# A change to a kernel

A Trainium2 kernel in raw Bass. Each change is traced through the code before it is run; then its result is given, and at the end why.

## The inputs

From the reference program:

~~~python
kernel_name = 'mk_gps_d2_gnn_r32_e562d3'
~~~

The reference program's inputs, by name, type and shape:

~~~text
x: float32 [625, 256]
src: int32 [20000]
dst: int32 [20000]
L0_gnn_W_l: float32 [256, 256]
L0_gnn_W_r: float32 [256, 256]
L0_gnn_att: float32 [4, 64]
L0_gnn_bias: float32 [256]
L0_gnn_gamma: float32 [256]
L0_gnn_beta: float32 [256]
L0_mix_ln1_g: float32 [256]
L0_mix_ln1_b: float32 [256]
L0_mix_Wx: float32 [256, 256]
L0_mix_bx: float32 [256]
L0_mix_Wq: float32 [32, 4]
L0_mix_Wk: float32 [32, 4]
L0_mix_Wv: float32 [32, 32]
L0_mix_Wo: float32 [256, 256]
L0_mix_bo: float32 [256]
L0_mix_ln2_g: float32 [256]
L0_mix_ln2_b: float32 [256]
L0_mix_W1: float32 [256, 1024]
L0_mix_b1: float32 [1024]
L0_mix_W2: float32 [1024, 256]
L0_mix_b2: float32 [256]
L0_ffn_gate_w: float32 [256, 16]
L0_ffn_gate_b: float32 [16]
L0_ffn_w1: float32 [16, 256, 512]
L0_ffn_w2: float32 [16, 256, 512]
L0_ffn_w3: float32 [16, 512, 256]
L1_gnn_Wq: float32 [256, 256]
L1_gnn_bq: float32 [256]
L1_gnn_Wk: float32 [256, 256]
L1_gnn_bk: float32 [256]
L1_gnn_Wv: float32 [256, 256]
L1_gnn_bv: float32 [256]
L1_gnn_Wskip: float32 [256, 256]
L1_gnn_bskip: float32 [256]
L1_gnn_Wgate: float32 [1, 768]
L1_gnn_bgate: float32 [1]
L1_gnn_ln_w: float32 [256]
L1_gnn_ln_b: float32 [256]
L1_gnn_prelu_a: float32 []
L1_mix_kln_weight: float32 [8, 1, 32]
L1_mix_kln_bias: float32 [8, 1, 32]
L1_mix_vln_weight: float32 [8, 1, 32]
L1_mix_vln_bias: float32 [8, 1, 32]
L1_ffn_ln1_w: float32 [256]
L1_ffn_ln2_w: float32 [256]
L1_ffn_wq: float32 [256, 256]
L1_ffn_wk: float32 [128, 256]
L1_ffn_wv: float32 [128, 256]
L1_ffn_wo: float32 [256, 256]
L1_ffn_router_w: float32 [8, 256]
L1_ffn_w1: float32 [8, 682, 256]
L1_ffn_w2: float32 [8, 256, 682]
L1_ffn_w3: float32 [8, 682, 256]
~~~

## The kernel

This version passes the check below. Parts that the changes do not touch are left out, as marked.

~~~python
from contextlib import ExitStack
import numpy as np
import concourse.bass as bass
from concourse import mybir
ALU = mybir.AluOpType
ACT = mybir.ActivationFunctionType
AX = mybir.AxisListType
F32 = mybir.dt.float32
BF16 = mybir.dt.bfloat16
F32R = mybir.dt.float32r
FP16 = mybir.dt.float16
I32 = mybir.dt.int32
U32 = mybir.dt.uint32
N, D, E = 625, 256, 20000
P, T = 125, 5
K2 = D // 128
CHUNKS = [(0, 375, (0, 1, 2)), (375, 250, (3, 4))]
H = 4
HD = D // H
EC = E // P
G = 5
NG = EC // G
NBLK = 8
DH = D // NBLK
KR = 4
FF = 4 * D
NE0, HID0 = 16, 512
NE1, HID1 = 8, 682
BIG = 1e30
OH = N + 1
BANKS = 8
SINGLE = 6
LOWEST = -3e38
VW = 96
LATE = SINGLE + 2
ONEHOTS = (2, 1, 1)
BEHIND = LATE - sum(ONEHOTS)
assert BEHIND % 2 == 0 and len(ONEHOTS) == LATE - 5
EDGE_LINKS = 3
ROUNDS = [(0, 2), (2, 2), (4, 1)]
NODE_TILES = [(0, 1), (2, 3, 4), ()]
assert (NG - LATE) % 4 == 0 and LATE % 4 == 0 and NG - LATE > 8
VECS = [["att", "g_bias", "g_gamma", "g_beta", "ln1_g", "ln1_b", "bo", "ln2_g", "ln2_b", "b2"],
        ["bv", "bskip", "wg_skip", "wg_rst", "wg_diff", "ln_w", "ln_b", "kln_w", "kln_b", "vln_w", "vln_b",
         "rms1", "rms2"]]
V_GATEB = len(VECS[0]) * D
V_SIZE0 = V_GATEB + NE0
V_BGATE = len(VECS[1]) * D
V_PRELU = V_BGATE + 1
V_SIZE = V_PRELU + 1
FB_BX, FB_B1, FB_BQ, FB_BK, FB_SIZE = 0, 2, 10, 12, 14
WCOLS = [[("lr", 512), ("wx", 256), ("wo", 256), ("w1", FF), ("gate0", NE0)],
         [("gq", 256), ("gk", 256), ("gvs", 512), ("aq", 256), ("aqr", 256), ("ak", 256), ("akr", 256), ("av", 128),
          ("ao", 256), ("gate1", NE1)]]
WOFF, W_SIZES = {}, []
# ... lines 56 to 61 left out
SLOTS = 128
# ... lines 63 to 69 left out
def after(eng, sem, value):
    if not (isinstance(value, int) and value <= 0):
        eng.wait_ge(sem, value)
def block_steps(eng, nblk, step):
    for b in range(3):
        step(b, b % 2)
    pairs = (nblk - 3 - 4) // 2
    with eng.Fori(0, pairs) as i:
        step(i * 2 + 3, 1)
        step(i * 2 + 4, 0)
    for b in range(3 + 2 * pairs, nblk):
        step(b, b % 2)
def scores_written(which, g, j, b):
    if isinstance(g, int) and g < SINGLE:
        return 16 * (g * G + j) * (1 - which)
    odd = (b + j) % 2
    before = 16 * SINGLE * G * (1 - which) + 8 * (j - SINGLE * G + odd * (1 - 2 * which))
    return g * (8 * G) + before
class Chain:
    def __init__(self, eng, sem, base=0):
        self.eng, self.sem, self.base, self.n = eng, sem, base, 0
    def note(self, ins):
        self.n += 1
        return ins.then_inc(self.sem, 1)
    def fence(self):
        self.eng.wait_ge(self.sem, self.base + self.n)
    def link(self, ins):
        self.note(ins)
        self.fence()
ARENA = 18436
def build(nc, x_in, src_in, dst_in, dst_cols_in, vec0_in, vec1_in, fb_in, w0_in, w1_in, w2_in, mixw_in, exp0_in, exp0o_in,
          exp1_in, exp1o_in, exp1r_in, rope_in, out):
    ctx = ExitStack()
    with ctx:
        sems = {}
        def sem(name):
            if name not in sems:
                sems[name] = ctx.enter_context(nc.semaphore(name))
            return sems[name]
        def sb(name, shape, dt=F32):
            return ctx.enter_context(nc.sbuf_tensor(name, shape, dt))
        xl_tab = nc.dram_tensor("xl_tab", [N, D], F32).ap()
        xr_tab = nc.dram_tensor("xr_tab", [N, D], F32).ap()
        row_tab = [nc.dram_tensor(f"row_tab{i}", [N, D], F32).ap() for i in range(2)]
        slot_y = nc.dram_tensor("slot_y", [NBLK0 * SLOTS, D], F32).ap()
        pair_scores = [nc.dram_tensor(f"pair_scores{i}", [N * N, H], F32).ap() for i in range(2)]
# ... lines 116 to 149 left out
        before = sb("before", [P, P], BF16)
# ... lines 151 to 168 left out
        with nc.sbuf_tensor("arena", [128, ARENA], F32) as arena:
            pass
        late_pads = [sb("late_pad0", [128, G * D])]
        late_hi = sb("late_hi", [128, T, D], F32R)
# ... lines 173 to 179 left out
        at += 2 * G * OH
        ohT, xr_hi, xr_lo = late_ohT[0:P], late_hi[0:P], late_lo[0:P]
        dst_row = fc[0:P, :, :].rearrange("p k n -> p (k n)").bitcast(I32).rearrange("p (s n) -> p s n", s=2)
        xr_parts = [xr_hi, xr_lo]
        w2 = arena[:, at:at + FF // 128 * D].rearrange("p (k n) -> p k n", n=D)
        at += FF // 128 * D
# ... lines 186 to 217 left out
        banks = [ctx.enter_context(nc.psum_tensor(f"bank{b}", [128, 512], F32)) for b in range(BANKS)]
# ... lines 219 to 224 left out
        def V(layer, name):
            i = VECS[layer].index(name) * D
            return vec[:, i:i + D].unsqueeze(1).to_broadcast([P, T, D])
        def Vt(layer, name, width=D):
            i = VECS[layer].index(name) * D
            return vec[:, i:i + width]
        def W(name, k):
            o, c = WOFF[name]
            return wres[:, k, o:o + c]
        def got(eng, name):
            b, n, _ = ticket[name if isinstance(name, tuple) else (name,)]
            eng.wait_ge(full[b], n)
            return banks[b], free[b]
        def read_out(eng, *key):
            last = {}
            for name, (b, _, n) in ticket.items():
                if name[:len(key)] == key:
                    last[b] = max(last.get(b, 0), n)
            assert last, key
            for b, n in last.items():
                eng.wait_ge(free[b], n)
        def halves(k, off, w):
            return [(slice(q * HD, (q + 1) * HD), fq[q * HD:(q + 1) * HD, k, q, off:off + w]) for q in range(2)]
# ... lines 248 to 250 left out
        def chunks_upto(ns):
            found = []
            for c, (off, w, tiles) in enumerate(CHUNKS):
                tiles = [t for t in tiles if t < ns]
                if tiles:
                    found.append((c, off, len(tiles) * P, tiles))
            return found
        def runs(tiles):
            found = []
            for i, (m, rows) in enumerate(tiles):
                if found and found[-1][3] == rows:
                    found[-1][2] += 1
                else:
                    found.append([i, m, 1, rows])
            return found
        block = ctx.enter_context(nc.Block())
        @block.tensor
        def _(pe):
            def group(name):
                b = ring["at"] % ring["n"]
                ring["at"] += 1
                return bank_for(name, b)
            def bank_for(name, b):
                if uses[b]:
                    pe.wait_ge(free[b], uses[b])
                uses[b] += 1
                fulls[b] += 1
                ticket[name if isinstance(name, tuple) else (name,)] = (b, fulls[b], uses[b])
                return banks[b], full[b]
            def all_free():
                for b in range(BANKS):
                    pe.wait_ge(free[b], uses[b])
            def to_fm(name, src):
                for k in range(K2):
                    for c, (off, w, tiles) in enumerate(CHUNKS):
                        bank, done = group((name, k, c))
                        for t in tiles:
                            mm = pe.transpose(bank[:, t * P - off:t * P - off + P],
                                              src[:, t, k * 128:(k + 1) * 128], ident[0:P, 0:P])
                        mm.then_inc(done, 1)
            def linear_tm(name, f, rhs, width, ks=K2):
                for t in range(T):
                    bank, done = group((name, t))
                    for k in range(ks):
                        mm = pe.matmul(bank[0:P, 0:width], f[:, k, t * P:(t + 1) * P], rhs(k),
                                       start=(k == 0), stop=(k == ks - 1))
                    mm.then_inc(done, 1)
            def linear_fm(name, f, weights, m_tiles, ks=K2):
                for m in range(m_tiles):
                    for c, (off, w, _) in enumerate(CHUNKS):
                        bank, done = group((name, m, c))
                        for k in range(ks):
                            mm = pe.matmul(bank[:, 0:w], W(weights, k)[:, m * 128:(m + 1) * 128],
                                           f[:, k, off:off + w], start=(k == 0), stop=(k == ks - 1))
                        mm.then_inc(done, 1)
# ... lines 306 to 352 left out
                    pe.matmul(bank[:, 0:w], kvbd[:, m * 128:(m + 1) * 128], fd[0:32, 1, off:off + w],
                              start=True, stop=True).then_inc(done, 1)
            read_out(pe, "qkv")
            linear_tm("attn", fb_, lambda k: W("wo", k), D)
            pe.wait_ge(sem("h2"), 1)
            to_fm("h2T", ta)
            read_out(pe, "h2T")
            linear_fm("m1", fb_, "w1", FF // 128)
            read_out(pe, "m1")
            pe.wait_ge(sem("w2_in"), 16)
            linear_tm("m2", mlp, lambda k: w2[:, k, :], D, ks=FF // 128)
            REST = N - 512
            all_free()
            pe.wait_ge(sem("zero16"), 1)
            def zeros(first):
                for m in range(T):
                    pe.matmul(banks[m][0:P, 0:512], zero16[0:1, 0:P], zero16[0:1, 0:512], start=first, stop=not first,
                              skip_group_check=True)
                pe.matmul(banks[5][0:P, 0:4 * REST], zero16[0:1, 0:P], zero16[0:1, 0:4 * REST], start=first,
                          stop=not first, skip_group_check=True)
                return pe.matmul(banks[6][0:P, 0:REST], zero16[0:1, 0:P], zero16[0:1, 0:REST], start=first,
                                 stop=not first, skip_group_check=True)
            zeros(True)
            def count(s, columns):
                for j in columns:
                    for m in range(T):
                        lhsT = oh[:, s, 1, j, m * P:(m + 1) * P]
                        pe.matmul(banks[m][0:P, 0:512], lhsT, oh[:, s, 0, j, 0:512], start=False, stop=False,
                                  skip_group_check=True)
                        rest = banks[5][0:P, m * REST:(m + 1) * REST] if m < 4 else banks[6][0:P, 0:REST]
                        mm = pe.matmul(rest, lhsT, oh[:, s, 0, j, 512:N], start=False, stop=False,
                                       skip_group_check=True)
                return mm
            def count_group(g, s):
                pe.wait_ge(sem("onehot"), g + 1)
                count(s, range(G)).then_inc(sem("onehot_used"), 1)
            with pe.Fori(0, (LATE - BEHIND) // 2) as i:
                for s in range(2):
                    count_group(i * 2 + s, s)
            def late_group(g, b):
                s = b % 2
                pe.wait_ge(sem("onehotT"), g - (LATE - 1))
                for r, (first, n) in enumerate(ROUNDS):
                    after(pe, sem("xr_read"), g * len(ROUNDS) + (r - LATE * len(ROUNDS)))
                    for j in range(n):
                        for part in range(2):
                            for t in range(T):
                                mm = pe.matmul(banks[7][0:P, j * D:(j + 1) * D],
                                               ohT[:, s, t, (first + j) * P:(first + j + 1) * P],
                                               xr_parts[part][:, t, :], start=(part == 0 and t == 0),
                                               stop=(part == 1 and t == T - 1))
                    mm.then_inc(sem("xr_made"), 1)
                    if r == 0:
                        pe.wait_ge(sem("onehot"), g + (1 - BEHIND))
                    mm = count(s, range(first, first + n))
                mm.then_inc(sem("onehot_used"), 1)
            for b in range(4):
                late_group(LATE + b, b)
            with pe.Fori(LATE // 4 + 1, NG // 4) as i:
                for b in range(4):
                    late_group(i * 4 + b, b)
            for g in range(NG - BEHIND, NG):
                count_group(g, g % 2)
            zeros(False).then_inc(sem("counted"), 1)
            pe.wait_ge(sem("counts_out"), 1)
            def attend(name, scores, v_rows, tiles_of):
                ring["n"] = 6
                def turn(i):
                    pe.wait_ge(sem(name + "_prob"), i + 1)
                    for c, off, w, tiles in chunks_upto(tiles_of(steps[i][0])):
                        bank, done = group((name, "pT", i, c))
                        for t in tiles:
                            mm = pe.transpose(bank[0:P, t * P - off:t * P - off + P],
                                              prob[:, i % 3, t * P:(t + 1) * P], ident[0:P, 0:P])
                        mm.then_inc(done, 1)
                def sum_v(i):
                    m, h = steps[i]
                    b = 6 + m % 2
                    if h == 0 and uses[b]:
                        pe.wait_ge(free[b], uses[b])
                    read_out(pe, name, "pT", i)
                    for t in range(tiles_of(m)):
                        mm = pe.matmul(banks[b][0:P, h * 128:h * 128 + VW], probT[:, i % 3, t * P:(t + 1) * P],
                                       v_rows(t, h), start=(t == 0), stop=(t == tiles_of(m) - 1))
                    mm.then_inc(sem(name + "_sum"), 1)
                    if h == H - 1:
                        uses[b] += 1
                        ticket[(name, "agg", m)] = (b, 0, uses[b])
                if scores:
                    scores(0, *steps[0])
                for i in range(len(steps) + 3):
                    if i + 1 < len(steps) and scores:
                        scores(i + 1, *steps[i + 1])
                    if 2 <= i < len(steps) + 2:
                        turn(i - 2)
                    if i >= 3:
                        sum_v(i - 3)
                ring["n"] = BANKS
            attend("l0", None, lambda t, h: xlr[:, t, h * HD:h * HD + VW], all_tiles)
            def experts(name, nblk, units, w_in, w_out, n_out):
                nu = len(units)
                def row_nodes(b, s):
                    pe.wait_ge(sem(name + "_sel"), b + 1)
                    after(pe, sem(name + "_ids"), b)
                    for q in range(2 * T):
                        mm = pe.matmul(banks[7][:, 0:2], sel[:, s, q, :], node_id[:, q % T, :], start=(q == 0),
                                       stop=(q == 2 * T - 1))
                    mm.then_inc(sem(name + "_nodes"), 1)
                def turn_rows(b, s):
                    pe.wait_ge(sem(f"{name}_xs{s}"), (b - s) * 8 + 16)
                    after(pe, sem(name + "_xsT"), b)
                    for k in range(K2):
                        mm = pe.transpose(banks[0][:, k * 128:(k + 1) * 128], xs[:, s, k * 128:(k + 1) * 128],
                                          ident[:, :])
                    mm.then_inc(sem(name + "_turned"), 1)
# ... lines 468 to 480 left out
                def output(b, s):
                    pe.wait_ge(sem(name + f"_wout{s}"), ((b - s) * 8 + 16) * n_out)
                    pe.wait_ge(sem(name + "_mul"), b * nu + nu)
                    after(pe, sem(name + "_ycopied"), b - 1)
                    flat = [x for tiles in units for x in tiles]
                    for m, rows in flat:
                        mm = pe.matmul(banks[5 + s][:, 0:D], hid[0:rows, s, m, :], w_out(s, m), start=(m == 0),
                                       stop=(m == len(flat) - 1))
                    mm.then_inc(sem(name + "_out"), 1)
                def step(b, s):
                    if not (isinstance(b, int) and b + 2 >= nblk):
                        row_nodes(b + 2, s)
                    if not (isinstance(b, int) and b + 1 >= nblk):
                        turn_rows(b + 1, 1 - s)
                    hidden(b, s)
                    if not (isinstance(b, int) and b == 0):
                        output(b - 1, 1 - s)
# ... lines 498 to 503 left out
            def ranks(name, ne):
                pe.wait_ge(sem(name + "_picked"), 1)
                for what, m in (("rank", before), ("total", ones16)):
                    bank, done = group((name, what))
                    pe.matmul(bank[0:P, 0:T * NE0], m[:, :], pick16[:, :, :].rearrange("p t e -> p (t e)"),
                              start=True, stop=True).then_inc(done, 1)
# ... lines 510 to 527 left out
            def l1_scores(i, m, h):
                k = h // 2
                for c, (off, w, _) in enumerate(CHUNKS):
                    bank, done = group(("l1", "s", i, c))
                    pe.matmul(bank[0:P, 0:w], fc[:, k, m * P:(m + 1) * P], fq[:, k, h % 2, off:off + w],
                              start=True, stop=True).then_inc(done, 1)
# ... lines 534 to 557 left out
            def l2_scores(i, m, h):
                g = h // 2
                for c, off, w, _ in chunks_upto(m + 1):
                    bank, done = group(("l2", "s", i, c))
                    pe.matmul(bank[0:P, 0:w], fq[:, g, h % 2, m * P:(m + 1) * P], fc[:, g, off:off + w],
                              start=True, stop=True).then_inc(done, 1)
# ... lines 564 to 577 left out
        def _(dve):
            own = Chain(dve, sem("dve_own"))
            v = nc.vector
            def inverse_root(dst, src, times, plus):
                n = dst.shape[1]
                val, bits, sq = root[:, 0, 0:n], root[:, 1, 0:n], root[:, 2, 0:n]
                own.link(v.tensor_scalar(val, src, times, plus, ALU.mult, ALU.add))
                own.link(v.tensor_scalar(bits.bitcast(I32), val.bitcast(I32), 1, None, ALU.logical_shift_right))
                own.link(v.tensor_scalar(dst.bitcast(I32), bits.bitcast(I32), -1.0, float(0x5F3759DF), ALU.mult,
                                         ALU.add))
                for _ in range(3):
                    own.link(v.tensor_tensor(sq, dst, dst, ALU.mult))
                    own.link(v.scalar_tensor_tensor(sq, sq, -0.5, val, ALU.mult, ALU.mult))
                    own.link(v.scalar_tensor_tensor(dst, sq, 1.5, dst, ALU.add, ALU.mult))
            def layernorm(src, dst, eps, done, stats_of=range(T)):
                for t in stats_of:
                    own.note(v.bn_stats(stats[:, t, :], src[:, t, :]))
                own.fence()
                for t in range(T):
                    own.note(v.bn_aggr(mv[:, t, :], stats[:, t, :]))
                own.fence()
                inverse_root(rstd[:, :], mv[:, :, 1], 1.0, eps)
                for t in range(T):
                    v.tensor_scalar(dst[:, t, :], src[:, t, :], mv[:, t, 0:1], rstd[:, t:t + 1], ALU.subtract,
                                    ALU.mult).then_inc(done[0], 1)
                dve.wait_ge(done[0], done[1])
            def affine(dst, layer, g, b, done):
                own.link(v.tensor_tensor(dst[:, :, :], dst[:, :, :], V(layer, g), ALU.mult))
                v.tensor_tensor(dst[:, :, :], dst[:, :, :], V(layer, b), ALU.add).then_inc(done, 1)
            def rmsnorm(src, dst, weight, junk, done):
                for t in range(T):
                    own.note(v.tensor_tensor_reduce(junk[:, t, :], src[:, t, :], src[:, t, :], 1.0 / D, 0.0, ALU.mult,
                                                    ALU.add, rsum[:, t:t + 1]))
                own.fence()
                inverse_root(rstd[:, :], rsum[:, :], 1.0, 1e-6)
                for t in range(T):
                    ins = v.scalar_tensor_tensor(dst[:, t, :], src[:, t, :], rstd[:, t:t + 1], Vt(1, weight), ALU.mult,
                                                 ALU.mult)
                ins.then_inc(done, 1)
            def from_fm(name, dst):
                for c, (off, w, _) in enumerate(CHUNKS):
                    bank, freed = got(dve, (name, 1, c))
                    v.tensor_copy(dst[:, 1, off:off + w], bank[:, 0:w]).then_inc(freed, 1)
            def copy_indices(g, b):
                for w, a in enumerate((srci, dsti, celli)):
                    ins = v.tensor_copy(idx_ring[:, b % 4, w, :], a[:, bass.ds(g * G, G)])
                ins.then_inc(sem("indices"), 1)
            def score_group(g, b, ch):
                s = b % 2
                dve.wait_ge(sem(f"gathered{s}"), (g - s) * (G * 16) + 2 * G * 16)
                zl, zr = gat[:, s, 0, :], gat[:, s, 1, :]
                ch.link(v.tensor_tensor(zl, zl, zr, ALU.add))
                finish_scores(g, b, ch, zr)
            def finish_scores(g, b, ch, zr):
# ... lines 632 to 640 left out
                v.tensor_reduce(sc_ring[:, s, :, :].rearrange("p g h -> p (g h)"),
                                zl.rearrange("p (a c) -> p a c", c=HD), AX.X, ALU.add).then_inc(sem("scored"), 1)
                if not (static and g + 2 >= NG):
                    copy_indices(g + 2, b + 2)
            def onehots(g, b):
                s = b % 2
                after(dve, sem("onehot_used"), g - 1)
                onehot_columns(g, s, range(G)).then_inc(sem("onehot"), 1)
            def onehot_columns(g, s, columns):
                for j in columns:
                    for w, a in enumerate((srcf, dstf)):
                        ins = v.tensor_scalar(oh[:, s, w, j, :], iota_n[:, :], a[:, bass.ds(g * G + j, 1)], None,
                                              ALU.is_equal)
                return ins
            def onehots_by_node(g, b, tiles):
                s = b % 2
                if 0 in tiles:
                    dve.wait_ge(sem(f"dst_row{s}"), g * 8 + (16 - 8 * (LATE + s)))
                    after(dve, sem("xr_made"), g * len(ROUNDS) - len(ROUNDS) * (LATE + 1))
                for t in tiles:
                    ins = v.tensor_scalar(ohT[:, s, t, :], dst_row[:, s, :], node_f[:, t:t + 1], None, ALU.is_equal)
                if T - 1 in tiles:
                    ins.then_inc(sem("onehotT"), 1)
            def late_group(g, b, ch):
                s = b % 2
                more = not (isinstance(g, int) and g + 1 >= NG)
                dve.wait_ge(sem(f"late{s}"), g * (8 * G) + (16 * G - 8 * G * (LATE + s)))
                for r, (first, n) in enumerate(ROUNDS):
                    dve.wait_ge(sem("xr_made"), g * len(ROUNDS) + (r + 1 - LATE * len(ROUNDS)))
                    zl = gat[:, s, 0, first * D:(first + n) * D]
                    v.tensor_tensor(zl, zl, banks[7][0:P, 0:n * D], ALU.add).then_inc(sem("xr_read"), 1)
                    if r == 0:
                        dve.wait_ge(sem("onehot_used"), g - BEHIND)
                    ins = onehot_columns(g + (1 - BEHIND), 1 - s, range(first, first + n))
                    if r == len(ROUNDS) - 1:
                        ins.then_inc(sem("onehot"), 1)
                    if more:
                        onehots_by_node(g + 1, b + 1, NODE_TILES[r])
                dve.wait_ge(sem("xr_read"), g * len(ROUNDS) + (1 - LATE) * len(ROUNDS))
                finish_scores(g, b, ch, tc[:, :, :].rearrange("p t d -> p (t d)"))
            early = Chain(dve, sem("edge_own"))
            def score_early(*groups):
                for g in groups:
                    score_group(g, g, early)
# ... lines 685 to 712 left out
            for t in range(T):
# ... lines 714 to 716 left out
                v.tensor_copy(td[:, t, :].rearrange("p (h c) -> p h c", h=NBLK), qv[:, :, KR:KR + DH])\
                    .then_inc(freed, 1)
            score_early(0)
            for c, (off, w, _) in enumerate(CHUNKS):
                bank, freed = got(dve, ("kT", c))
                v.tensor_copy(fd[0:32, 0, off:off + w], bank[0:32, 0:w]).then_inc(freed, 1)
            read_out(dve, "kT")
            own.link(v.tensor_reduce(kstat[:, 0:1], fd[0:32, 0, :], AX.X, ALU.max))
            v.tensor_scalar(kstat[:, 1:2], kstat[:, 0:1], -1.0, None, ALU.mult).then_inc(sem("kmax"), 1)
            own.fence()
            q4 = te[:, :, 0:32].rearrange("p t (h r) -> p t h r", h=NBLK)
            qst = hstat[:, 0, :].rearrange("p (t h) -> p t h", t=T)
            qsu = hstat[:, 1, :].rearrange("p (t h) -> p t h", t=T)
            def spread(a):
                return a.unsqueeze(3).to_broadcast([P, T, NBLK, KR])
            own.link(v.tensor_reduce(qst, q4, AX.X, ALU.max))
            v.tensor_tensor(q4, q4, spread(qst), ALU.subtract).then_inc(sem("qshift"), 1)
            dve.wait_ge(sem("kexp"), 1)
            own.link(v.reciprocal(kstat[:, 0:1], kstat[:, 2:3]))
            v.tensor_scalar(fd[0:32, 0, :], fd[0:32, 0, :], kstat[:, 0:1], None, ALU.mult).then_inc(sem("ksoft"), 1)
            dve.wait_ge(sem("qexp"), 1)
            own.link(v.tensor_reduce(qst, q4, AX.X, ALU.add))
            own.link(v.reciprocal(qsu, qst))
            v.tensor_tensor(q4, q4, spread(qsu), ALU.mult).then_inc(sem("qsoft"), 1)
            score_early(1)
            bank, freed = got(dve, "kN")
            v.tensor_copy(te[:, :, 32:64], bank[0:P, 0:160].rearrange("p (t r) -> p t r", t=T))\
                .then_inc(freed, 1)
            for c, (off, w, _) in enumerate(CHUNKS):
                bank, freed = got(dve, ("qT", c))
                v.tensor_copy(fd[0:32, 1, off:off + w], bank[0:32, 0:w]).then_inc(freed, 1)
            bank, freed = got(dve, "kv")
            dve.wait_ge(sem("blocks"), 1)
            v.tensor_tensor(kvbd[:, :], bank[0:32, 0:D], block4[:, :], ALU.mult)\
                .then_inc(freed, 1)
            for c, (off, w, _) in enumerate(CHUNKS):
                bank, freed = got(dve, ("qkv", 1, c))
                v.tensor_copy(fb_[:, 1, off:off + w], bank[:, 0:w]).then_inc(freed, 1)
            for t in range(T):
                bank, freed = got(dve, ("attn", t))
                v.tensor_tensor(tb[:, t, :], bank[0:P, 0:D], tb[:, t, :], ALU.add).then_inc(freed, 1)
            read_out(dve, "attn")
            score_early(2)
            layernorm(tb, ta, 1e-5, (sem("ln"), 2 * T))
            affine(ta, 0, "ln2_g", "ln2_b", sem("h2"))
            own.link(v.tensor_tensor(tb[:, :, :], tb[:, :, :], V(0, "b2"), ALU.add))
            from_fm("h2T", fb_)
            score_early(3, 4)
            for t in range(T):
                bank, freed = got(dve, ("m2", t))
                v.tensor_tensor(tb[:, t, :], bank[0:P, 0:D], tb[:, t, :], ALU.add).then_inc(freed, 1)
            read_out(dve, "m2")
            dve.wait_ge(sem("iotas"), 5)
            own.link(v.tensor_tensor(x[:, :, :], x[:, :, :], tb[:, :, :], ALU.add))
            o = 0
            for g, n in zip(range(5, LATE), ONEHOTS):
                for _ in range(n):
                    onehots(o, o % 2)
                    o += 1
                score_early(g)
            xr = xlr[:, :, D:2 * D]
            own.link(v.tensor_copy(xr_hi, xr))
            own.link(v.tensor_tensor(xr_lo, xr, xr_hi.bitcast(F32), ALU.subtract))
            onehots(LATE - BEHIND, 0)
            onehots_by_node(LATE, 0, range(T))
            late0 = LATE * EDGE_LINKS
            per = EDGE_LINKS - 1
            ch = Chain(dve, sem("edge_own"), late0)
            for b in range(4):
                late_group(LATE + b, b, ch)
            with dve.Fori(LATE // 4 + 1, NG // 4 - 1) as i:
                ch = Chain(dve, sem("edge_own"), i * (4 * per) + (late0 - LATE * per))
                for b in range(4):
                    late_group(i * 4 + b, b, ch)
            ch = Chain(dve, sem("edge_own"), late0 + (NG - 4 - LATE) * per)
            for b in range(4):
                late_group(NG - 4 + b, b, ch)
            for g in range(NG - BEHIND + 1, NG):
                onehots(g, g % 2)
            def merge_scores(m):
                dve.wait_ge(sem(f"sdense{m % 2}"), 32 * (m // 2 + 1))
                both = sdense[:, m % 2, :, :, :].rearrange("p w n h -> p w (n h)")
                own.link(v.tensor_tensor(both[:, 0, :], both[:, 0, :], both[:, 1, :], ALU.max))
            merge_scores(0)
            REST = N - 512
            dve.wait_ge(sem("counted"), 1)
            for w in range(2):
                dve.wait_ge(sem(f"blank{w}"), T * 16)
            for m in range(T):
                own.note(v.tensor_copy(cnt[:, m, 0:512], banks[m][0:P, :]))
            own.note(v.tensor_copy(cnt[:, 0:4, 512:N], banks[5][0:P, 0:4 * REST].rearrange("p (m n) -> p m n", m=4)))
            v.tensor_copy(cnt[:, 4, 512:N], banks[6][0:P, 0:REST]).then_inc(sem("counts_out"), 1)
            own.fence()
            dve.wait_ge(sem("counts_out"), 1)
            own.link(v.tensor_scalar(nmask[:, :, :], cnt[:, :, :], 0.0, -BIG, ALU.is_equal, ALU.mult))
            def attend(name, take_scores, tiles_of, weigh, guard, dst, beside=None):
                def maxima(i):
                    m, h = steps[i]
                    if not weigh and i >= 3:
                        dve.wait_ge(sem(name + "_prob"), i - 2)
                    take_scores(i, m, h)
                    v.tensor_scalar(rneg[:, i:i + 1], rmx[:, i:i + 1], -1.0, None, ALU.mult)\
                        .then_inc(sem(name + "_max"), 1)
                def weights(i):
                    if not weigh:
                        return
                    m, h = steps[i]
                    dve.wait_ge(sem(name + "_exp"), i + 1)
                    if i >= 3:
                        read_out(dve, name, "pT", i - 3)
                    v.tensor_tensor_reduce(prob[:, i % 3, :], expd[:, i % 3, :], cnt[:, m, :], 1.0, 0.0, ALU.mult,
                                           ALU.add, rden[:, i:i + 1]).then_inc(sem(name + "_prob"), 1)
                def normalize(m):
                    cols = slice(m * H, (m + 1) * H)
                    dve.wait_ge(sem(name + "_prob"), (m + 1) * H)
                    own.link(guard(rrec[:, cols], rden[:, cols]))
                    own.link(v.reciprocal(rrec[:, cols], rrec[:, cols]))
                    dve.wait_ge(sem(name + "_sum"), (m + 1) * H)
                    b = 6 + m % 2
                    v.tensor_tensor(dst[:, m, :].rearrange("p (h c) -> p h c", h=H),
                                    banks[b][0:P, :].rearrange("p (h c) -> p h c", h=H)[:, :, 0:HD],
# ... lines 838 to 853 left out
            def l0_take(i, m, h):
                if h == 0 and m > 0:
                    merge_scores(m)
                v.tensor_tensor_reduce(masked[:, i % 3, :], sdense[:, m % 2, 0, :, h], nmask[:, m, :], 1.0, LOWEST,
                                       ALU.add, ALU.max, rmx[:, i:i + 1]).then_inc(sem("l0_taken"), 1)
                dve.wait_ge(sem("l0_taken"), i + 1)
            def from_banks(name, mask, scale, tiles_of):
                def take(i, m, h):
                    parts = chunks_upto(tiles_of(m))
                    for c, off, w, _ in parts:
                        bank, freed = got(dve, (name, "s", i, c))
                        v.tensor_tensor_reduce(
                            masked[:, i % 3, off:off + w], bank[0:P, 0:w], mask(m, off, w), scale, -3e38,
                            ALU.add, ALU.max, (rmx if c == 0 else rmx_a)[:, i:i + 1]).then_inc(freed, 1)
                    read_out(dve, name, "s", i)
                    if len(parts) == 2:
                        own.link(v.tensor_tensor(rmx[:, i:i + 1], rmx[:, i:i + 1], rmx_a[:, i:i + 1], ALU.max))
                return take
# ... lines 872 to 882 left out
            def route(name, gate_name, ne, nblk, bias, eps):
# ... lines 884 to 892 left out
                own.link(v.tensor_reduce(rmax[:, :], lg[:, :, 0:ne], AX.X, ALU.max))
                v.tensor_tensor(lg[:, :, 0:ne], lg[:, :, 0:ne], wide(rmax), ALU.subtract)\
                    .then_inc(sem(gate_name + "_sh"), 1)
                dve.wait_ge(sem(gate_name + "_exp"), 1)
# ... lines 897 to 949 left out
            def experts(name, nblk, units, then):
                nu = len(units)
                def select(b, s):
                    after(dve, sem(name + "_nodes"), b - 1)
                    after(dve, sem(name + "_shift"), b)
                    v.tensor_tensor(sel[:, s, :, :], iota_s[:, :].unsqueeze(1).to_broadcast([P, 2 * T, SLOTS]),
                                    slot_rel[:, :].unsqueeze(2).to_broadcast([P, 2 * T, SLOTS]), ALU.is_equal)\
                        .then_inc(sem(name + "_sel"), 1)
                    dve.wait_ge(sem(name + "_sel"), b + 1)
                    v.tensor_scalar(slot_rel[:, :], slot_rel[:, :], float(SLOTS), None, ALU.subtract)\
                        .then_inc(sem(name + "_shift"), 1)
                def node_ids(b, s):
                    dve.wait_ge(sem(name + "_nodes"), b + 1)
                    after(dve, sem(name + "_turned"), b - 1)
                    v.tensor_copy(ids[:, s, :], banks[7][:, 0:1]).then_inc(sem(name + "_ids"), 1)
# ... lines 965 to 981 left out
                def copy_y(b, s):
                    dve.wait_ge(sem(name + "_out"), b + 1)
                    if not (isinstance(b, int) and b < 2):
                        dve.wait_ge(sem(f"{name}_stored{s}"), (b - s) * 8)
                    v.tensor_copy(ys[:, s, :], banks[5 + s][:, 0:D]).then_inc(sem(name + "_ycopied"), 1)
# ... lines 987 to 1023 left out
            def gate_parts(t):
                skip = xlr[:, t, D:2 * D]
                own.link(v.tensor_tensor(ta[:, t, :], skip, te[:, t, :], ALU.subtract))
                for j, (a, w) in enumerate(((skip, "wg_skip"), (te[:, t, :], "wg_rst"), (ta[:, t, :], "wg_diff"))):
                    own.note(v.tensor_tensor_reduce(tb[:, t, :], a, Vt(1, w), 1.0, 0.0, ALU.mult, ALU.add,
                                                    gpart[:, j, t:t + 1]))
                    own.fence()
            def beside_l1(i):
                if i == 0:
                    own.link(v.tensor_reduce(hstat[:, 0, :], heads(xn), AX.X, ALU.add))
                elif i == 1:
                    own.link(v.tensor_scalar(hstat[:, 0, :], hstat[:, 0, :], 1.0 / DH, None, ALU.mult))
                    own.link(v.tensor_tensor(heads(td), heads(xn), hb(0), ALU.subtract))
                elif i == 2:
                    own.link(v.tensor_tensor(tc[:, :, :], td[:, :, :], td[:, :, :], ALU.mult))
# ... lines 1039 to 1124 left out
            def from_fm(name, dst):
                for c, (off, w, _) in enumerate(CHUNKS):
                    bank, freed = got(act, (name, 0, c))
                    a.activation(dst[:, 0, off:off + w], bank[:, 0:w], ACT.Copy).then_inc(freed, 1)
            def biased(name, f, bias, func=ACT.Identity, tiles=(0,)):
                for m in tiles:
                    for c, (off, w, _) in enumerate(CHUNKS):
                        bank, freed = got(act, (name, m, c))
                        a.activation(f[:, m, off:off + w], bank[:, 0:w], func, bias=fbias[:, bias + m:bias + m + 1])\
                            .then_inc(freed, 1)
# ... lines 1135 to 1162 left out
                def turned_out(i):
                    if i >= 3:
                        act.wait_ge(sem(name + "_sum"), i - 2)
                    for c, off, w, _ in chunks_upto(tiles_of(steps[i][0])):
                        bank, freed = got(act, (name, "pT", i, c))
                        a.activation(probT[:, i % 3, off:off + w], bank[0:P, 0:w], ACT.Copy).then_inc(freed, 1)
# ... lines 1169 to 1173 left out
            def shares(name, ne):
                act.wait_ge(sem(name + "_sh"), 1)
                a.activation(pr[:, :, 0:ne], lg[:, :, 0:ne], ACT.Exp).then_inc(sem(name + "_exp"), 1)
            def experts(name, nblk, units):
                nu = len(units)
                def copy_turned(b, s):
                    act.wait_ge(sem(name + "_turned"), b + 1)
                    after(act, sem(name + "_hid"), (b - 1) * nu)
                    a.activation(xsT[:, s, :, :], banks[0][:, 0:2 * SLOTS].rearrange("p (k n) -> p k n", k=K2),
                                 ACT.Copy).then_inc(sem(name + "_xsT"), 1)
                def store(b, s):
                    act.wait_ge(sem(name + "_ycopied"), b + 1)
                    act.dma_start(slot_y[bass.ds(b * SLOTS, SLOTS), :], ys[:, s, :])\
                        .then_inc(sem(f"{name}_stored{s}"), 16)
# ... lines 1188 to 1230 left out
        def _(pool):
# ... lines 1232 to 1271 left out
            def gather(g, b, j):
                late = not isinstance(g, int) or g >= LATE
                for w, tab in enumerate((xl_tab,) if late else (xl_tab, xr_tab)):
                    p.indirect_dma_start(
                        out=gat[:, b % 2, w, j * D:(j + 1) * D], out_offset=None, in_=tab,
                        in_offset=bass.IndirectOffsetOnAxis(ap=idx_ring[:, b % 4, w, j:j + 1], axis=0))\
                        .then_inc(sem(f"late{b % 2}" if late else f"gathered{b % 2}"), 16)
            def scatter(g, b, j):
                static = isinstance(g, int)
                which = 0 if static and g < SINGLE else (b + j) % 2
                after(pool, sem(f"scattered{which}"), scores_written(which, g, j, b))
                pool.sem_inc(sem("pool_turn"), 1)
                p.indirect_dma_start(
                    out=pair_scores[which], in_=sc_ring[:, b % 2, j, :], in_offset=None,
                    out_offset=bass.IndirectOffsetOnAxis(ap=idx_ring[:, b % 4, 2, j:j + 1], axis=0))\
                    .then_inc(sem(f"scattered{which}"), 16)
            def turn(g, b):
                pool.wait_ge(sem("indices"), g + 1)
                pool.wait_ge(sem("scored"), g - 1)
                pool.sem_inc(sem("pool_turn"), 1)
                for j in range(G):
                    gather(g, b, j)
                    scatter(g - 2, b - 2, j)
# ... lines 1295 to 1308 left out
            for g in (NG - 2, NG - 1):
                pool.wait_ge(sem("scored"), g + 1)
                for j in range(G):
                    scatter(g, g, j)
            for w in range(2):
                pool.wait_ge(sem(f"scattered{w}"), scores_written(w, NG, 0, NG))
            def choices(name, tab, nblk):
                def gather_rows(b, s):
                    pool.wait_ge(sem(name + "_ids"), b + 1)
                    after(pool, sem(name + "_turned"), b - 1)
                    pool.sem_inc(sem("pool_turn"), 1)
                    p.indirect_dma_start(out=xs[:, s, :], out_offset=None, in_=tab,
                                         in_offset=bass.IndirectOffsetOnAxis(ap=ids[:, s, :], axis=0))\
                        .then_inc(sem(f"{name}_xs{s}"), 16)
                pool.wait_ge(sem(name + "_tab"), 16)
                block_steps(pool, nblk, gather_rows)
                for s in range(2):
                    pool.wait_ge(sem(f"{name}_stored{s}"), 16 * ((nblk + 1 - s) // 2))
                for t in range(T):
                    for j in range(2):
                        p.indirect_dma_start(out=yg[:, j, t, :], out_offset=None, in_=slot_y,
                                             in_offset=bass.IndirectOffsetOnAxis(ap=sloti[:, j, t:t + 1], axis=0))\
                            .then_inc(sem(f"back{t}"), 16)
            choices("e0", row_tab[0], NBLK0)
            pool.wait_ge(sem("e0_added"), 2 * T)
            for q in range(2):
                p.memset(fq[(1 - q) * HD:(2 - q) * HD, :, q, :], 0.0).then_inc(sem("fq_zeros"), 1)
            choices("e1", row_tab[1], NBLK1)
        @block.sync
        def _(sp):
            sp.dma_start(x[:, :, :], x_in.rearrange("(t p) d -> p t d", p=P)).then_inc(sem("x_in"), 16)
            n_lr = WOFF["lr"][1]
            sp.dma_start(wres[:, :, 0:n_lr], w0_in[:, :, 0:n_lr]).then_inc(sem("wlr_in"), 16)
            sp.dma_start(srci[:, :], src_in).then_inc(sem("edges_in"), 16)
            sp.dma_start(dsti[:, :], dst_in).then_inc(sem("edges_in"), 16)
            sp.dma_start(vec[:, 0:V_SIZE0], vec0_in.partition_broadcast(P)).then_inc(sem("vec0_in"), 16)
            sp.dma_start(fbias[:, :], fb_in).then_inc(sem("fb_in"), 16)
            sp.dma_start(wres[:, :, n_lr:W_SIZES[0]], w0_in[:, :, n_lr:]).then_inc(sem("w0_in"), 16)
            sp.wait_ge(sem("mixw0"), 1)
            for q in range(4):
                rows = slice(32 * q, 32 * q + 32)
                sp.dma_start(mixw[rows, q, :], mixw_in[:, 0:KR + DH]).then_inc(sem("mixw_in"), 16)
                for k in range(K2):
                    at = (4 * k + q) * KR
                    sp.dma_start(mixk[rows, k, at:at + KR], mixw_in[:, KR + DH:]).then_inc(sem("mixw_in"), 16)
            cells = [t.rearrange("(m p n) h -> m p (n h)", m=T, p=P) for t in pair_scores]
            def blank_cells(w, tiles):
                for m in tiles:
                    sp.dma_start(cells[w][m], cnt[:, 0:4, :].rearrange("p m n -> p (m n)"))\
                        .then_inc(sem(f"blank{w}"), 16)
            sp.wait_ge(sem("blank"), 1)
            blank_cells(0, range(3))
            read_out(sp, "lr")
            for w, tab in enumerate((xl_tab, xr_tab)):
                sp.dma_start(tab.rearrange("(t p) d -> p t d", p=P), xlr[:, :, w * D:(w + 1) * D])\
                    .then_inc(sem("tables"), 16)
            blank_cells(0, range(3, T))
            sp.dma_start(w2, w2_in).then_inc(sem("w2_in"), 16)
            sp.wait_ge(sem("h2"), 1)
            blank_cells(1, range(T))
            rows = dst_cols_in.rearrange("(g c) p -> g (c p)", c=G)
            def dst_rows(g, s):
                after(sp, sem("onehotT"), g - (LATE + 1))
                sp.dma_start(dst_row[:, s, :], rows[bass.ds(g, 1), :].rearrange("a n -> (a n)").partition_broadcast(P))\
                    .then_inc(sem(f"dst_row{s}"), 16)
            dst_rows(LATE, 0)
            dst_rows(LATE + 1, 1)
            with sp.Fori(LATE // 2 + 1, NG // 2) as i:
                for s in range(2):
                    dst_rows(i * 2 + s, s)
            for w in range(2):
                sp.wait_ge(sem(f"scattered{w}"), scores_written(w, NG, 0, NG))
            for m in range(T):
                if m == 1:
                    sp.wait_ge(sem("counts_out"), 1)
                if m >= 2:
                    sp.wait_ge(sem("l0_taken"), (m - 1) * H)
                for w in range(2):
                    sp.dma_start(sdense[:, m % 2, w, :, :].rearrange("p n h -> p (n h)"), cells[w][m])\
                        .then_inc(sem(f"sdense{m % 2}"), 16)
            def expert_weights(name, nblk, nu, w_in, w_outs):
                def owned(b, *weights):
                    owner = sp.value_load(bown_i[0:1, bass.ds(b, 1)], min_val=0, max_val=w_in.shape[0] - 1)
                    return [w[bass.ds(owner, 1)].rearrange("e p n -> (e p) n") for w in weights]
                def load_out(b, s):
                    parts = owned(b, *w_outs)
                    after(sp, sem(name + "_out"), b - 1)
                    for part, slot in zip(parts, (exo, exo_r)):
                        sp.dma_start(slot[0:part.shape[0], s, 0:part.shape[1]], part)\
                            .then_inc(sem(f"{name}_wout{s}"), 16)
                def load(b, s):
                    w, = owned(b, w_in)
                    after(sp, sem(name + "_hid"), (b - 1) * nu)
                    sp.dma_start(exw[:, s, 0:w.shape[1]], w).then_inc(sem(f"{name}_in{s}"), 16)
                    if not (isinstance(b, int) and b == 0):
                        load_out(b - 1, 1 - s)
                sp.wait_ge(sem(name + "_owners"), 1)
                block_steps(sp, nblk, load)
                load_out(nblk - 1, (nblk - 1) % 2)
            def store_rows(name, tab, src):
                sp.dma_start(tab.rearrange("(t p) d -> p t d", p=P), src[:, :, :]).then_inc(sem(name + "_tab"), 16)
            sp.wait_ge(sem("xn1"), T)
            store_rows("e0", row_tab[0], xn)
            expert_weights("e0", NBLK0, 1, exp0_in, [exp0o_in])
            sp.wait_ge(sem("e0_slots"), 1)
            sp.dma_start(wres[:, :, 0:W_SIZES[1]], w1_in).then_inc(sem("w1_in"), 16)
            sp.dma_start(vec[:, 0:V_SIZE], vec1_in.partition_broadcast(P)).then_inc(sem("vec1_in"), 16)
            sp.wait_ge(sem("e0_added"), 2 * T)
            sp.dma_start(rope, rope_in).then_inc(sem("rope_in"), 16)
            read_out(sp, "l2", "agg")
            sp.wait_ge(sem("flat"), 1)
            store_rows("e1", row_tab[1], ta)
            expert_weights("e1", NBLK1, 2, exp1_in, [exp1o_in, exp1r_in])
            for t in range(T):
                sp.wait_ge(sem("e1_added"), 2 * t + 2)
                sp.dma_start(out[t * P:(t + 1) * P, :], x[:, t, :]).then_inc(sem("out"), 16)
            sp.wait_ge(sem("out"), T * 16)
def kernel(**inputs):
    import concourse.bacc as bacc
    from concourse.bass_utils import run_bass_kernel_spmd
    a = {k: np.asarray(v) for k, v in inputs.items()}
    def halves(*ws):
        w = np.concatenate(ws, axis=-1)
        return w.reshape(K2, 128, w.shape[-1]).transpose(1, 0, 2)
    def columns(v):
        return v.reshape(-1, 128).T
# ... lines 1435 to 1448 left out
    rope = np.stack([np.tile(np.cos(emb).T, (2, 1)), np.tile((np.sin(emb) * sign).T, (2, 1))], axis=1)
    def expert(win, wgate, wout, rows):
        n_exp, _, hidden = win.shape
        w_in = np.concatenate([w.reshape(n_exp, K2, 128, hidden).transpose(0, 2, 1, 3).reshape(n_exp, 128, -1)
                               for w in (win, wgate)], axis=2)
        main = hidden // rows * rows
        w_out = wout[:, :main].reshape(n_exp, -1, rows, D).transpose(0, 2, 1, 3).reshape(n_exp, rows, -1)
        return w_in, w_out, wout[:, main:]
# ... lines 1457 to 1482 left out
    for name, v in arrays.items():
        v = np.ascontiguousarray(v)
        in_map[f"in_{name}"] = v
        args.append(nc.dram_tensor(f"in_{name}", v.shape, mybir.dt.from_np(v.dtype), kind="ExternalInput").ap())
    args.append(nc.dram_tensor("out_x", (N, D), F32, kind="ExternalOutput").ap())
# ... lines 1488 to 1490 left out
~~~

## The check

Each version is built for the chip and then run in the instruction-level simulator with its race detector on. The run must end, and the outputs must be finite and agree with the reference within bounds. A version can fail by a data race, a semaphore race, a deadlock, NaN or inf, wrong values, a read of memory that it has not written, or a refusal by the build. The simulator fills memory that was never written with NaN and refuses most reads of bytes that still belong to an earlier tile.

## Change 1, to the kernel above

~~~diff
--- before.py
+++ after.py
@@ -406,6 +406,7 @@
                         pe.wait_ge(sem("onehot"), g + (1 - BEHIND))
                     mm = count(s, range(first, first + n))
                 mm.then_inc(sem("onehot_used"), 1)
+            pe.wait_ge(sem("xr_parts"), 1)
             for b in range(4):
                 late_group(LATE + b, b)
             with pe.Fori(LATE // 4 + 1, NG // 4) as i:
@@ -773,12 +774,14 @@
                 for _ in range(n):
                     onehots(o, o % 2)
                     o += 1
-                score_early(g)
+                if g < LATE - 1:
+                    score_early(g)
             xr = xlr[:, :, D:2 * D]
+            onehots_by_node(LATE, 0, range(T))
             own.link(v.tensor_copy(xr_hi, xr))
-            own.link(v.tensor_tensor(xr_lo, xr, xr_hi.bitcast(F32), ALU.subtract))
-            onehots(LATE - BEHIND, 0)
-            onehots_by_node(LATE, 0, range(T))
+            onehots(o, o % 2)
+            score_early(LATE - 1)
+            v.tensor_tensor(xr_lo, xr, xr_hi.bitcast(F32), ALU.subtract).then_inc(sem("xr_parts"), 1)
             late0 = LATE * EDGE_LINKS
             per = EDGE_LINKS - 1
             ch = Chain(dve, sem("edge_own"), late0)
@@ -1364,13 +1367,15 @@
                     .then_inc(sem("tables"), 16)
             blank_cells(0, range(3, T))
             sp.dma_start(w2, w2_in).then_inc(sem("w2_in"), 16)
-            sp.wait_ge(sem("h2"), 1)
-            blank_cells(1, range(T))
             rows = dst_cols_in.rearrange("(g c) p -> g (c p)", c=G)
             def dst_rows(g, s):
                 after(sp, sem("onehotT"), g - (LATE + 1))
                 sp.dma_start(dst_row[:, s, :], rows[bass.ds(g, 1), :].rearrange("a n -> (a n)").partition_broadcast(P))\
                     .then_inc(sem(f"dst_row{s}"), 16)
+            for m in range(T):
+                sp.wait_ge(sem("scored"), m + 1)
+                blank_cells(1, [m])
+            sp.wait_ge(sem("h2"), 1)
             dst_rows(LATE, 0)
             dst_rows(LATE + 1, 1)
             with sp.Fori(LATE // 2 + 1, NG // 2) as i:
~~~

### Trace

1. The hunks in order.
 - PE: adds `pe.wait_ge(sem("xr_parts"), 1)` after the `late_group` definition and before the first late groups. New semaphore `xr_parts`.
 - DVE: `score_early(7)` leaves the loop. The new order is `onehots_by_node(8, 0, ...)` (ohT slot 0), `xr_hi` copy, `onehots(o, o % 2)`, `score_early(7)`, then `xr_lo` with an increment of `xr_parts` in place of a link on `dve_own`.
 - SP: `blank_cells(1, range(T))` behind `h2` becomes five single blanks behind `scored` 1 to 5. `h2` is waited for after them, before `dst_rows`. Touches `cnt` (read), `pair_scores[1]`, `blank1`, and `dst_row` (over `fc`).

2. Constants: SINGLE = 6, LATE = 8, ONEHOTS = (2, 1, 1), BEHIND = 4, NG = 160/5 = 32. The loop over g = 5, 6, 7 builds one-hots 0,1 then 2 then 3, so o = 4 at its end. The old call was `onehots(LATE - BEHIND, 0)` = `onehots(4, 0)`; the new one is `onehots(4, 0)` as well. Same group and slot.

3. Can PE and DVE block each other? DVE at `onehots(4, 0)` waits for `onehot_used` ≥ 3. PE counts groups 0 to 3 in `pe.Fori(0, (LATE - BEHIND) // 2)`, two trips of two, needing `onehot` 1 to 4, all of which come from the DVE loop. The new PE wait stands after that Fori, so it cannot hold back these counts. DVE then scores 7, writes `xr_lo` and raises `xr_parts` to 1, and PE enters group 8. There it needs `onehotT` ≥ 8 - 7 = 1 (given earlier), and `onehot` ≥ 8 - 3 = 5 (onehots 4, also given earlier). The loops after that are unchanged: DVE's group 8 waits for `xr_made` ≥ 1, which PE gives after its first round. No cycle here.

4. What does `onehotT` no longer cover? Before, its increment followed the links of both parts, so PE's wait on it implied that hi and lo had landed. Now `onehotT` comes first. PE reads `xr_parts[part][:, t, :]` for both parts. `xr_hi` completes at `own.link(v.tensor_copy(xr_hi, xr))`, on which DVE itself waits before it issues `xr_lo`. The increment is attached to `xr_lo`, so it fires at completion of that engine instruction. PE waits for it once, ahead of every late group, Fori included. Value 1 has a single incrementer in the printed code. Both reads are ordered.

5. Does `xr_lo` read a finished `xr_hi`? The Trainium skill's VectorE page says program order alone does not make a same-engine read-after-write safe. The link above puts a wait between them, with more work in between. `xlr[:, :, D:2*D]` is only read here, and late groups use `tc` as scratch. Both operands are SBUF with the dtypes as before, so the instruction forms are unchanged and legal.

6. Where do hi, lo and ohT live? The arena is closed, then `late_pad0` of G*D = 1280 words and `late_hi` of T*D = 1280 words are laid over it. `gat[:, s, w, j*D:...]` has s outside w, each part 1280 words. If `gat` opens the arena, the pad covers gat[0][0] and hi covers gat[0][1], the zr half of slot 0. Lines 173 to 179, placing lo and ohT, are left out. Is hi safe before score 7? Group 6 was the last user of zr in slot 0. Its gathers were waited for by `gathered0`; its add is linked, and its final reduce reads zl. Group 8's gather into slot 0 is late, so `for w, tab in enumerate((xl_tab,) ...)` writes only w = 0. Group 7 uses slot 1. Hi is safe under that layout.

7. Is lo safe? It is still written after `score_early(7)`, as before, wherever it lies. One difference is that it now directly follows the scoring instructions instead of following the hi link. The final reduce of `finish_scores` reads zl and writes `sc_ring`; it does not name zr. The middle lines are left out, but `EDGE_LINKS = 3` with one link for the add leaves two links for them, as `per = 2` shows. Gathers of group 9 into slot 1 write w = 0 only. No printed overlap.

8. ohT is written earlier than before: ahead of group 7's scoring. Would it overlap group 7's zr in slot 1, with the gather in flight? Its size is 2·5·625 float32r = 6250 words, and its address is in the unprinted lines. If it began on gat[1][1] it would be broken; the printed lines do not say so, and it remains the chief uncertainty. Its other possible former users (`w2`, `mlp`) are done by `read_out(dve, "m2")`, which stands ahead. Buffers that late scoring also uses cannot overlap it in the passing version.

9. Inputs of that ohT write: DVE waits for `dst_row0` ≥ 64 + 16 - 64 = 16, and the `xr_made` guard is 24 - 27 < 0, skipped. SP must therefore issue `dst_rows(8, 0)` before score 7. SP needs `scored` 1 to 5 and `h2`. Group 4 gives `scored` = 5 in `score_early(3, 4)`, ahead of m2 on DVE, and `h2` is given before that. So SP gets there while DVE still has groups 5 and 6. The write over `fc` is still behind `h2` and later than before, so no earlier reader of `fc` is uncovered. SP's next wait, at g = 10, is for `onehotT` ≥ 1, met once group 8 is built.

10. Blanks: tile 0 goes out at `scored` ≥ 1, now before `h2`. Source `cnt` was filled before `sp.wait_ge(sem("blank"), 1)`, already passed, and blank 0 reads the same bytes. DVE overwrites `cnt` only after `blank0` and `blank1` ≥ 80; five increments of 16 still give 80. `pair_scores[1]` is first scattered to with g = 6, in `turn(8, ...)`, which needs `scored` ≥ 7.

11. Could Pool wait for `blank1` too early and form a ring? Its wait is in left-out lines 1295 to 1308. The last blank now needs group 4 scored, thus gathered by turn 4. A wait before turn 6 or 8 is harmless, since turn 6 itself needs `scored` ≥ 5. In the old version the blank needed `h2`, after score 2, so a wait at or before turn 2 was already impossible. Only an odd placement before turn 3 or 4 would hang, and no scatter with `which` = 1 calls for it.

12. Does group 7 get its gather? Pool's turn 7 needs `indices` ≥ 8, copied in group 5's finish, and `scored` ≥ 6, given by group 5. Neither depends on the moved work. One fewer link on `dve_own` is consistent, as the Chain counts in Python.

13. Weighing: every printed wait can be met and every printed read is covered. The riskiest accesses are `xr_hi` and ohT written while group 7 is in flight. The first closes on the s-outside-w indexing of `gat` with `late_pad0`; PE's reads of both parts close on `pe.wait_ge(sem("xr_parts"), 1)`. The residue is ohT's unprinted address, which would give a race. The forecast is a pass.

Verdict before the run: it passes the check (chance of passing: 82 in 100).

### Result

The version passed the check.

## Why change 1 passed

A near version failed with a data race:

~~~text
RaceCondition: Single-core race (core 0)
READ(late_hi) without proper synchronization with prior op WRITE(late_hi) which is DVE instruction #247, but this READ is only synchronized with DVE instructions through #246.
Prior Instruction I-4145 : DVE TensorCopy out=[dt.float32r@late_hi_set:[[1280, 125], [1, 1280]]] in=[dt.float32@xlr_set+256:[[2560, 125], [512, 5], [1, 256]]]  update:S[dve_own]++1
Current Instruction I-448 :  PE Matmult wait:S[onehotT]>=1 out=[dt.float32@bank7_set:[[512, 125], [1, 256]]] in=[dt.float32r@late_hi_set:[[1280, 125], [1, 256]], dt.float32r@late_ohT_set:[[6250, 125], [1, 125]]] start_tensor_calc=True stop_tensor_calc=False tile_size=(128, 128) tile_position=(0, 0) 
~~~

From that version to this one:

~~~diff
--- before.py
+++ after.py
@@ -407,4 +407,5 @@
                     mm = count(s, range(first, first + n))
                 mm.then_inc(sem("onehot_used"), 1)
+            pe.wait_ge(sem("xr_parts"), 1)
             for b in range(4):
                 late_group(LATE + b, b)
@@ -781,5 +782,5 @@
             onehots(o, o % 2)
             score_early(LATE - 1)
-            own.link(v.tensor_tensor(xr_lo, xr, xr_hi.bitcast(F32), ALU.subtract))
+            v.tensor_tensor(xr_lo, xr, xr_hi.bitcast(F32), ALU.subtract).then_inc(sem("xr_parts"), 1)
             late0 = LATE * EDGE_LINKS
             per = EDGE_LINKS - 1
~~~

The change splits a signal that used to cover three writes. In the starting kernel `onehots_by_node(LATE, 0, range(T))` came after the linked writes of `xr_hi` and `xr_lo`, so PE's wait on `onehotT` implied both parts had landed. Moved ahead of the `xr_hi` copy, `onehotT` now says only that ohT slot 0 is ready.

What keeps the version right is the pair `.then_inc(sem("xr_parts"), 1)` on the `xr_lo` subtract and `pe.wait_ge(sem("xr_parts"), 1)` ahead of every late group. `xr_hi` is covered too, because `own.link` makes DVE wait for it before `xr_lo` is issued. The wait follows PE's count of groups 0 to 3, so DVE's `onehots(4, 0)` can still get `onehot_used` ≥ 3.

The near version lacked that pair. Its message shows I-448, a PE Matmult waiting on `S[onehotT]>=1` and reading `late_hi`, while the writer I-4145 is DVE instruction #247 and PE is synchronized only through #246. The increment of `dve_own` on I-4145 gave PE no order. The deciding rule, stated by the message and shown in the code: a wait on a compute instruction's increment covers the producer's compute work up to that increment, not later writes on that engine.

The trace in hindsight. The forecast was right. Step 4 decided it: it saw that `onehotT` no longer covers hi and lo, and closed both reads on `xr_parts`, one increment and one wait at 1. Step 3 showed that this wait makes no cycle. Steps 6, 7 and 8 rested on left-out layout lines: the places of `gat`, `late_lo` and `late_ohT`. Step 11 rested on Pool's unprinted wait. The pass shows that the simulator met no race or hang there; it does not print the addresses, and nothing was run on a chip.

To carry over. When a signalling instruction is moved ahead of writes that its semaphore used to cover, list every buffer the waiter reads and find, for each, an increment on the write itself or, for a compute write, on a later compute instruction or a drain of that engine, and a wait on it before the read.
